# Rescheduling of the batch pipeline in the attention block: statistics, normalisation and weight quantization moved to other steps, x prefetched one batch further ahead, loop bounds and ring padding adjusted

A Trainium2 kernel in raw Bass, reviewed for correctness before it was run.

## The reference

~~~python
import numpy as np
import jax
import jax.numpy as jnp
def _softmax(x, axis=-1):
    return jax.nn.softmax(x, axis=axis)
def _gelu(x):
    return jax.nn.gelu(x, approximate=True)
def _silu(x):
    return jax.nn.silu(x)
def _sigmoid(x):
    return jax.nn.sigmoid(x)
def _layernorm(x, axis=-1, eps=1e-05):
    m = jnp.mean(x, axis=axis, keepdims=True)
    v = jnp.var(x, axis=axis, keepdims=True)
    return (x - m) / jnp.sqrt(v + eps)
def _scatter_add(tgt, idx, src, axis=0):
    return tgt.at[idx].add(src)
def _segment_sum(src, seg, n):
    return jax.ops.segment_sum(src, seg, n)
kernel_name = 'mk_seq_preln_d1_jaxref_r4_537309'
def setup_inputs(seed: int=0):
    np.random.seed(seed)
    _w = jnp.asarray
    def _L0_attn_setup():
        import jax, jax.numpy as jnp
        import numpy as np
        B, T, E, H = (2, 512, 256, 16)
        D = E // H
        key = jax.random.key(seed)
        k = jax.random.split(key, 6)
        return {'x': jax.random.normal(k[0], (B, T, E), dtype=jnp.float32), 'w_att_val': jax.random.normal(k[1], (H, D, D), dtype=jnp.float32) * (6.0 / D) ** 0.5, 'wv_w': jax.random.normal(k[2], (E, E), dtype=jnp.float32) * E ** (-0.5), 'wv_b': jnp.zeros((E,), dtype=jnp.float32), 'out_w': jax.random.normal(k[3], (E, E), dtype=jnp.float32) * E ** (-0.5), 'out_b': jnp.zeros((E,), dtype=jnp.float32)}
    _L0_attn_in = _L0_attn_setup()
    def _L0_ffn_setup():
        import jax, jax.numpy as jnp
        import numpy as np
        BLOCK = 16
        _GRID = jnp.array([0.0, 0.5, 1.0, 1.5, 2.0, 3.0, 4.0, 6.0], dtype=jnp.float32)
        _MID = jnp.array([0.25, 0.75, 1.25, 1.75, 2.5, 3.5, 5.0], dtype=jnp.float32)
        def fp4_quant_dequant(x):
            shape = x.shape
            xb = x.reshape(shape[:-1] + (shape[-1] // BLOCK, BLOCK))
            scale = jnp.max(jnp.abs(xb), axis=-1, keepdims=True) / 6.0
            scale = jnp.maximum(scale, jnp.float32(1e-12))
            xn = xb / scale
            idx = jnp.searchsorted(_MID, jnp.abs(xn))
            q = _GRID[idx] * jnp.sign(xn) * scale
            return q.reshape(shape)
        def fp4_linear(x, w):
            xq = fp4_quant_dequant(x)
            wq = fp4_quant_dequant(w)
            return jnp.einsum('bsk,nk->bsn', xq, wq)
        key = jax.random.key(seed)
        k1, k2, k3, k4 = jax.random.split(key, 4)
        H, I = (256, 704)
        x = jax.random.normal(k1, (4, 1024, H), dtype=jnp.float32)
        w_gate = jax.random.normal(k2, (I, H), dtype=jnp.float32) * 0.02
        w_up = jax.random.normal(k3, (I, H), dtype=jnp.float32) * 0.02
        w_down = jax.random.normal(k4, (H, I), dtype=jnp.float32) * 0.02
        return {'x': x, 'w_gate': w_gate, 'w_up': w_up, 'w_down': w_down}
    _L0_ffn_in = _L0_ffn_setup()
    _d = {'L0_attn_x': _L0_attn_in['x'], 'L0_attn_w_att_val': _L0_attn_in['w_att_val'], 'L0_attn_wv_w': _L0_attn_in['wv_w'], 'L0_attn_wv_b': _L0_attn_in['wv_b'], 'L0_attn_out_w': _L0_attn_in['out_w'], 'L0_attn_out_b': _L0_attn_in['out_b'], 'L0_ffn_w_gate': _L0_ffn_in['w_gate'], 'L0_ffn_w_up': _L0_ffn_in['w_up'], 'L0_ffn_w_down': _L0_ffn_in['w_down']}
    _x0 = _d['L0_attn_x']
    _d['L0_attn_x'] = jax.random.normal(jax.random.fold_in(jax.random.key(seed), 1), (16, 512, 256), dtype=_x0.dtype)
    del _x0
    return _d
def reference(L0_attn_x, L0_attn_w_att_val, L0_attn_wv_w, L0_attn_wv_b, L0_attn_out_w, L0_attn_out_b, L0_ffn_w_gate, L0_ffn_w_up, L0_ffn_w_down):
    def _L0_attn_ref(x, w_att_val, wv_w, wv_b, out_w, out_b):
        import jax, jax.numpy as jnp
        import numpy as np
        B, T, E, H = (2, 512, 256, 16)
        D = E // H
        b, t, e = x.shape
        h, d, _ = w_att_val.shape
        x_h = x.reshape(b, t, h, d).transpose(0, 2, 1, 3)
        xw = jnp.einsum('bhtd,hde->bhte', x_h, w_att_val)
        att = jnp.einsum('bhte,bhse->bhts', xw, x_h) / jnp.sqrt(jnp.asarray(d, x.dtype))
        att = jax.nn.softmax(att, axis=-1)
        vx = x @ wv_w.T + wv_b
        vx = vx.reshape(b, t, h, d).transpose(0, 2, 1, 3)
        o = jnp.einsum('bhts,bhsd->bhtd', att, vx)
        o = o.transpose(0, 2, 1, 3).reshape(b, t, e)
        return o @ out_w.T + out_b
    def _L0_ffn_ref(x, w_gate, w_up, w_down):
        import jax, jax.numpy as jnp
        import numpy as np
        BLOCK = 16
        _GRID = jnp.array([0.0, 0.5, 1.0, 1.5, 2.0, 3.0, 4.0, 6.0], dtype=jnp.float32)
        _MID = jnp.array([0.25, 0.75, 1.25, 1.75, 2.5, 3.5, 5.0], dtype=jnp.float32)
        def fp4_quant_dequant(x):
            shape = x.shape
            xb = x.reshape(shape[:-1] + (shape[-1] // BLOCK, BLOCK))
            scale = jnp.max(jnp.abs(xb), axis=-1, keepdims=True) / 6.0
            scale = jnp.maximum(scale, jnp.float32(1e-12))
            xn = xb / scale
            idx = jnp.searchsorted(_MID, jnp.abs(xn))
            q = _GRID[idx] * jnp.sign(xn) * scale
            return q.reshape(shape)
        def fp4_linear(x, w):
            xq = fp4_quant_dequant(x)
            wq = fp4_quant_dequant(w)
            return jnp.einsum('bsk,nk->bsn', xq, wq)
        gate = fp4_linear(x, w_gate)
        y = fp4_linear(x, w_up)
        h = jax.nn.silu(gate) * y
        return fp4_linear(h, w_down)
    x = L0_attn_x
    x = x + _L0_attn_ref(_layernorm(x, axis=-1), L0_attn_w_att_val, L0_attn_wv_w, L0_attn_wv_b, L0_attn_out_w, L0_attn_out_b)
    x = x + _L0_ffn_ref(_layernorm(x, axis=-1), L0_ffn_w_gate, L0_ffn_w_up, L0_ffn_w_down)
    return x
_drawn_inputs = setup_inputs
def setup_inputs(seed=0):
    import zlib
    import numpy as np
    out = dict(_drawn_inputs(seed))
    spreads = {'L0_attn_wv_b': (0.0, 0.1), 'L0_attn_out_b': (0.0, 0.1)}
    factors = {}
    for name, (base, spread) in spreads.items():
        noise = np.random.default_rng([zlib.crc32(name.encode()), seed]).standard_normal(out[name].shape)
        drawn = base * np.exp(spread * noise) if base else spread * noise
        out[name] = jnp.asarray(drawn.astype(out[name].dtype))
    for name, factor in factors.items():
        out[name] = (out[name] * factor).astype(out[name].dtype)
    return out
~~~

## The kernel before

This version passed the check below.

Parts that the change does not touch are left out, as marked.

~~~python
import concourse.bass as bass
from concourse import mybir
from contextlib import ExitStack
F32 = mybir.dt.float32
F32R = mybir.dt.float32r
ALU = mybir.AluOpType
ACT = mybir.ActivationFunctionType
AX = mybir.AxisListType
P = 128
B, T, E = 16, 512, 256
H, D = 16, 16
I = 704
TT = T // P
TILES = B * TT
HALVES = E // P
HH = H // HALVES
QUAD = 4
QUADS = H // QUAD
PAIRS = 2
ROWS = 2
BLK = 16
VW = 32
KM = 4 * D
STORES = (4 + 2) * 16
SLABS = 2 * I // P * HALVES + HALVES * ((I + P - 1) // P)
UNIT = 3
UNITS = B - 2
FK = [(k * P, min(P, I - k * P)) for k in range((I + P - 1) // P)]
CH = I // 2
SHIFT_MIN = 2.0 ** 22 + 2
TIE_DOWN = 1.0 - 2.0 ** -22
SCALE_MIN = 1e-12
EPS = 1e-5
# ... lines 34 to 52 left out
def build(nc, x, w_att, wv_w, wv_b, out_w, out_b, w_gate, w_up, w_down, out):
    def dram(name, shape, dt):
        return nc.dram_tensor(name, shape, dt, kind="Internal").ap()
# ... lines 56 to 61 left out
    with whole:
        def sb(name, shape, dt=F32, ctx=whole):
            return ctx.enter_context(nc.sbuf_tensor(name, shape, dt))
# ... lines 65 to 76 left out
        sems = {n: whole.enter_context(nc.semaphore(n)) for n in
# ... lines 78 to 116 left out
def first_block(nc, ctx, x, w_att, wv_w, wv_b, out_w, out_b,
                xn, splits, v_dense, stats, mean_var, rstd, minus_half, eps, ident, x_all, out_T, out_bias,
                x_rows, q_rows, sems, qw_cols, vw_T, v_bias, q_stack, x_stack):
    def sb(name, shape, dt=F32):
        return ctx.enter_context(nc.sbuf_tensor(name, shape, dt))
    def pb(name, shape):
        return ctx.enter_context(nc.psum_tensor(name, shape, F32))
    def sem(name):
        return ctx.enter_context(nc.semaphore(name))
# ... lines 126 to 147 left out
    TURNS = [([vw_dh[:, n, a * P:(a + 1) * P] for a in range(HALVES) for n in range(HALVES)],
              vw_T[:, :, :], (vw_ordered, HALVES)),
             ([ow[:, n, a * P:(a + 1) * P] for a in range(HALVES) for n in range(HALVES)],
              out_T[:, :, :], (ow_loaded, 16))]
    with nc.Block() as block:
        @block.sync
        def _(sp):
            def load_x(at, n, loaded):
                sp.dma_start(x_all[:, at * TT:(at + n) * TT, :],
                             x[at:at + n].rearrange("b (s p) e -> p (b s) e", p=P)).then_inc(loaded, 16)
            def store(a, dst, rows):
                for k, t in enumerate(rows):
                    sp.dma_start(dst[0:1, a, k].rearrange("o d h t -> (o d h) t"), t[:, a, :].bitcast(F32))\
                      .then_inc(stored[a], 16)
            load_x(0, 1, x_first)
            sp.dma_start(vw[:, :, :], wv_w.rearrange("(n p) e -> p n e", p=P)).then_inc(vw_loaded, 16)
            sp.dma_start(v_bias[:, :], wv_b.partition_broadcast(P)).then_inc(bias_loaded, 16)
            load_x(1, 1, x_second)
            sp.dma_start(ow[:, :, :], out_w.rearrange("(n p) e -> p n e", p=P)).then_inc(ow_loaded, 16)
            sp.dma_start(out_bias[:, :], out_b.partition_broadcast(P)).then_inc(bias_loaded, 16)
# ... lines 168 to 197 left out
        def _(act):
            def move(n):
                src, dst, _ = TURNS[n]
                act.wait_ge(turned, n + 1)
                rows = dst.shape[0]
                bank = turn_bank[n % 2][0:rows, 0:len(src), :]
                if len(dst.shape) == 2:
                    bank = bank.rearrange("p n t -> p (n t)")
                elif dst.shape[1] != len(src):
                    bank = bank.rearrange("p (a n) t -> p a (n t)", a=dst.shape[1])
                act.activation(dst, bank, ACT.Copy).then_inc(moved, 1)
# ... lines 209 to 217 left out
            for a in range(HALVES):
                act.wait_ge(q_made, a + 1)
                act.activation(qh[:, a, :], q_bank[a][:, :], ACT.Copy, scale=D ** -0.5).then_inc(qh_done, 1)
            move(1)
        @block.tensor
# ... lines 223 to 249 left out
        def _(dve):
            def statistics(d):
                wait(dve, mv_done, TT * d)
                for s in range(TT):
# ... lines 254 to 276 left out
            dve.wait_ge(x_first, 16)
            statistics(0)
            aggregate(0)
            normalize(0)
# ... lines 281 to 286 left out
            dve.wait_ge(x_second, 16)
            statistics(1)
            low_q(0)
            low_q(1)
# ... lines 291 to 297 left out
def attention_block(nc, ctx, x, max_rows, w_gate, w_up, w_down, slabs, slabs_kept,
# ... lines 299 to 301 left out
    def sb(name, shape, dt=F32):
        return ctx.enter_context(nc.sbuf_tensor(name, shape, dt))
    def pb(name, shape):
        return ctx.enter_context(nc.psum_tensor(name, shape, F32))
    def sem(name):
        return ctx.enter_context(nc.semaphore(name))
# ... lines 308 to 326 left out
    scores = [pb(f"scores{k}", [P, T]) for k in range(QUAD)]
    ring = [pb(f"ring{k}", [P, T]) for k in range(4)]
    stack_loaded = [sems[f"stack_loaded{g}"] for g in range(QUADS)]
    max_loaded = [sem(f"max_loaded{g}") for g in range(QUADS)]
# ... lines 331 to 335 left out
    STACK = ROWS * 3 * 16
# ... lines 337 to 345 left out
    w_copied, w_loaded, w_stored = sem("w_copied"), sem("w_loaded"), sem("w_stored")
    w_peak, w_scaled, w_inverted, w_tied, w_in_units, w_magnified, w_shifted, w_unshifted, w_quantized = (
        sem(n) for n in ("w_peak", "w_scaled", "w_inverted", "w_tied", "w_in_units", "w_magnified",
                         "w_shifted", "w_unshifted", "w_quantized"))
    LAST = B * QUADS - 1
    IN_STEP = {(0, 1): ("x0", "rows3"), (0, 3): ("q0", "x1", "turn0"), (1, 1): ("weights", "rows0"), (1, 3): ("v0", "turn1"),
               (2, 1): ("q1", "rows1"), (2, 3): ("proj0",), (3, 1): ("v1",), (3, 3): ("proj1", "rows2")}
    ALL = [kind for kinds in IN_STEP.values() for kind in kinds]
    PREPARE = ("x0", "q0", "x1", "q1", "v0", "v1")
    FINISH = ("rows3", "turn0", "turn1", "proj0", "proj1")
    BY_ACT = [kind for kind in ALL if kind[0] in "xqw" or kind[:4] == "turn"]
    BY_DVE = [kind for kind in ALL if kind not in BY_ACT]
    TILES_IN_RING = []
    for g in range(QUADS):
        for j in range(TT):
            TILES_IN_RING += [("max", g, QUAD * j + k) for k in range(QUAD)]
            if j % 2 == 0:
                TILES_IN_RING.append(("pv", g, j // 2))
            else:
                TILES_IN_RING += IN_STEP[g, j]
    TILES_IN_RING += [None] * (-len(TILES_IN_RING) % len(ring))
    AT = {tile: n for n, tile in enumerate(TILES_IN_RING) if tile}
    def bank(tile):
        return ring[AT[tile] % len(ring)]
    def stands(kind, b):
        if not isinstance(b, int):
            return True
        if b < 0 or b > B:
            return False
        return {0: kind not in FINISH and kind != "weights", B - 1: kind not in PREPARE and kind != "weights",
                B: kind in FINISH}.get(b, True)
    def use(kind, b, kinds=ALL):
        order = [k for k in kinds if stands(k, b)]
        if isinstance(b, int):
            before = sum(stands(k, n) for n in range(b) for k in kinds)
        else:
            before = len(kinds) * b - sum(not stands(k, 0) for k in kinds)
        return before + order.index(kind)
    def uses_before(b, kinds):
        if isinstance(b, int):
            return sum(stands(k, n) for n in range(b) for k in kinds)
        return len(kinds) * b - sum(not stands(k, 0) for k in kinds)
    def in_ring(tile, b):
        if tile is None:
            return False
        if isinstance(tile, str):
# ... lines 392 to 405 left out
    def room(tiles, b):
        counts, sample = {}, {}
        for tile in tiles:
            n, c, probe = AT[tile], b, b if isinstance(b, int) else 2
            while True:
                n -= len(ring)
                if n < 0:
                    n, c, probe = n + len(TILES_IN_RING), c - 1, probe - 1
                if isinstance(b, int) and c < -1:
                    break
                if in_ring(TILES_IN_RING[n], c):
                    semaphore, count = emptied(TILES_IN_RING[n], c)
                    size = emptied(TILES_IN_RING[n], probe)[1]
                    if semaphore not in counts or size > sample[semaphore]:
                        counts[semaphore], sample[semaphore] = count, size
                    break
        return list(counts.items())
    def prepared(c):
        return not isinstance(c, int) or c < B
    def quantizing(b):
        return not isinstance(b, int) or b < UNITS
    STATS = [(1, 0), (1, 1), (1, 2), (2, 0)]
    AGGREGATE = (2, 1)
    WEIGHTS = {(1, 0): "peak", (1, 1): "scale", (1, 2): "invert", (2, 0): "shift", (2, 1): "unshift"}
    POOL_STEP = {(0, 0): ("maxima", "values0", "halves", "x0"), (0, 1): ("values1",), (0, 3): ("values2",),
                 (1, 0): ("maxima", "q0", "values3"), (1, 1): ("halves", "x1"),
                 (1, 2): ("tie", "units"), (2, 0): ("maxima",),
                 (2, 1): ("halves",), (2, 2): ("deviation", "quantized"), (2, 3): ("q1",), (3, 0): ("maxima", "normal0"),
                 (3, 1): ("halves", "normal1"), (3, 2): ("normal2",), (3, 3): ("normal3",)}
    ZEROED = 2
    POOL_SET = ZEROED + 3 + ROWS + 2 * QUADS
    COPIES = 14
    def head_of(place):
        return 2 * (place % ROWS) + place // ROWS
    with nc.Block() as block:
        @block.gpsimd
        def _(pool):
            def fill(n, at, value):
                wait(pool, pool_set, n)
                pool.memset(at, value).then_inc(pool_set, 1)
                return n + 1
            def set_up():
# ... lines 448 to 459 left out
                return n
            def deviation(d):
                pool.wait_ge(mv_done, TT * (d + 1))
                wait(pool, xn_done, TT * d)
# ... lines 464 to 503 left out
            def normalize(d, s):
                if s == 0:
                    pool.wait_ge(rstd_done, d + 1)
                    pool.wait_ge(misc_ready, use("x1", d - 2) + 1)
                else:
                    pool.wait_ge(xn_done, TT * d + s)
# ... lines 510 to 516 left out
            def weights(task, b):
                if task == "tie":
                    pool.wait_ge(w_peak, b + 1)
                    pool.tensor_tensor(w_raw[:, :], w_raw[:, :], tie_down[:, :].broadcast_to([P, UNIT * P]), ALU.mult).then_inc(w_tied, 1)
                elif task == "units":
                    pool.wait_ge(w_tied, b + 1)
                    pool.wait_ge(w_inverted, b + 1)
                    pool.tensor_tensor(blocks(w_units[:, :]), blocks(w_raw[:, :]), spread(w_inverse[:, :], BLK),
                                       ALU.mult).then_inc(w_in_units, 1)
                else:
                    pool.wait_ge(w_unshifted, b + 1)
                    pool.tensor_tensor(blocks(w_level[:, :]), blocks(w_units[:, :]), spread(w_scale[:, :], BLK),
                                       ALU.mult).then_inc(w_quantized, 1)
            def batch(b):
                first = isinstance(b, int) and b == 0
                last = isinstance(b, int) and b == B - 1
                for g in range(QUADS):
                    for j in range(TT):
                        for task in POOL_STEP.get((g, j), ()):
                            if task == "maxima":
                                if not (last and g == 3):
                                    split_maxima(QUADS * b + g + 1, (g + 1) % QUADS, first and g == 0)
                            elif task[:6] == "values":
                                ready_values(b, int(task[6]), first)
                            elif task == "halves":
                                if not (first and g == 0):
                                    add_halves(QUADS * b + g - 1, (g - 1) % QUADS)
                            elif task in ("tie", "units", "quantized"):
                                if quantizing(b):
                                    weights(task, b)
                            elif task == "deviation":
                                if prepared(b + 2):
                                    deviation(b + 2)
                            elif task[:6] == "normal":
                                if prepared(b + 2):
                                    normalize(b + 2, int(task[6]))
                            elif prepared(b + 1):
                                split(task, b)
            pool.memset(w_turned[:, :], 0.0).then_inc(w_stored, 16)
            pool.wait_ge(pool_set, set_up())
            split_maxima(0, 0, True)
            batch(0)
            with pool.Fori(1, B - 2) as b:
                batch(b)
            batch(B - 2)
            batch(B - 1)
            add_halves(LAST, QUADS - 1)
        @block.sync
        def _(sp):
            def store(c, a, dst, name, rows):
                sp.wait_ge(x_low if name[0] == "x" else q_low, HALVES * (c - 1) + a + 1)
                for k, t in enumerate(rows):
                    sp.dma_start(dst[bass.ds(c, 1), a, k].rearrange("o d h t -> (o d h) t"),
                                 t[:, a, :].bitcast(F32)).then_inc(stored[a], 16)
            def store_half(c, a):
                store(c, a, x_rows, f"x{a}", (xh, xl, xl, xh))
                store(c, a, q_rows, f"q{a}", (qh, ql))
            def batch(b):
                last = isinstance(b, int) and b == B - 1
                for g in range(QUADS):
                    i = QUADS * b + g
                    if not last:
# ... lines 579 to 581 left out
                        load_stacks(sp, b + 1, g, x_stack, q_stack, x_rows, q_rows, stored, stack_loaded)
                        if g == 3 and quantizing(b + 1):
                            sp.wait_ge(w_quantized, b + 1)
                            load_weights(b + 1)
                        if g == 1 and stands("weights", b):
                            store_weights(b)
            def load_weights(b):
                sp.dma_start(w_raw[:, :].rearrange("p (s c) -> p s c", c=P),
                             slabs[bass.ds(UNIT * b, UNIT)].rearrange("s p c -> p s c")).then_inc(w_loaded, 16)
            def store_weights(b):
                sp.wait_ge(kept_used, use("weights", b, BY_ACT) + 1)
                sp.dma_start(slabs_kept[bass.ds(UNIT * (b - 1), UNIT)].rearrange("s p c -> p s c"),
                             w_turned[:, :].rearrange("p (s c) -> p s c", c=P)).then_inc(w_stored, 16)
            for g in range(2, QUADS):
                load_stacks(sp, 0, g, x_stack, q_stack, x_rows, q_rows, stored, stack_loaded)
            sp.wait_ge(w_copied, 16 * COPIES)
            load_weights(0)
            batch(0)
            with sp.Fori(1, B - 2) as b:
                batch(b)
            batch(B - 2)
            sp.wait_ge(sum_used, use("v1", B - 2, BY_DVE) + 1)
            gate_up_T, down_T = ffn_weights(xn, splits)
            sp.wait_ge(w_stored, 16 * (1 + UNITS))
            sp.wait_ge(w_loaded, 16 * (UNITS + 1))
            gate_up_kept = slabs_kept[0:2 * I // P * HALVES].rearrange("(r a) p c -> a p r c", a=HALVES)
            for a in range(HALVES):
                sp.dma_start(gate_up_T[:, a, :].rearrange("p (r c) -> p r c", c=P), gate_up_kept[a])\
                  .then_inc(ffn_loaded, 16)
            down_kept = slabs_kept[2 * I // P * HALVES:SLABS].rearrange("(n k) p c -> k p n c", n=HALVES)
            for k, (_, width) in enumerate(FK):
                sp.dma_start(down_T[k][0:width, :].rearrange("p (n c) -> p n c", c=P), down_kept[k, 0:width])\
                  .then_inc(ffn_loaded, 16)
            batch(B - 1)
            sp.wait_ge(ffn_loaded, 16 * (HALVES + len(FK)))
        @block.tensor
        def _(pe):
# ... lines 619 to 653 left out
            def prepare(kind, c):
# ... lines 655 to 662 left out
                else:
                    pe.wait_ge(kept_used, use("x1", c - 1, BY_ACT) + 1)
                    for half in range(2):
                        s = 2 * a + half
# ... lines 667 to 708 left out
            def quad(b, g, first, last):
# ... lines 710 to 712 left out
                for j in range(TT):
# ... lines 714 to 724 left out
                        weigh_values(b, g, False)
                    for kind in IN_STEP.get((g, j), ()):
                        if stands(kind, b):
                            other(kind, b)
            def batch(b):
                for g in range(QUADS):
                    quad(b, g, isinstance(b, int) and b == 0, isinstance(b, int) and b == B - 1)
            for g in range(2):
                for n in range(PAIRS * TT):
                    max_scores(-1, g + 2, n)
            pe.wait_ge(pool_set, POOL_SET)
            batch(0)
            with pe.Fori(1, B - 2) as b:
                batch(b)
            batch(B - 2)
            batch(B - 1)
            weigh_values(B, 0, True)
            for kind in [kind for kind in ALL if kind in FINISH]:
                other(kind, B)
        @block.scalar
        def _(act):
            def exponentials(i, j, start):
                for k in range(QUAD):
                    act.wait_ge(s_ready, QUAD * (TT * i + j) + k + 1)
                    if k == 0 and j % 2 == 0 and not start:
                        act.wait_ge(pv_done, 2 * (i - 1) + 1 + j // 2)
                    act.activation(probs[j][:, k, :], scores[k][:, :], ACT.Exp).then_inc(p_ready, 1)
# ... lines 752 to 765 left out
            def weight_magnitude(b):
                act.wait_ge(w_in_units, b + 1)
                act.activation(w_level[:, :], w_units[:, :], ACT.Abs, scale=2.0 ** 22).then_inc(w_magnified, 1)
            def keep(kind, c):
                a = int(kind[1])
# ... lines 771 to 774 left out
                else:
                    wait(act, q_low, HALVES * (c - 1) + a)
                    act.activation(raw_q[:, :], bank(kind)[:, :], ACT.Copy, scale=D ** -0.5).then_inc(kept_used, 1)
            def quad(b, g, first, last):
                i = QUADS * b + g
                for j in range(TT):
                    exponentials(i, j, first and g == 0)
                    if j == 0 and not (first and g == 0):
                        end_half(i - 1, (g - 1) % QUADS)
                    if j == 2:
                        begin_half(i, g)
                    for kind in IN_STEP.get((g, j), ()):
                        if stands(kind, b) and kind[:4] == "turn":
                            turn(kind, b)
                        if stands(kind, b) and kind[0] in "xq":
                            keep(kind, b + 1)
                        if stands(kind, b) and kind == "weights":
                            keep_weights(b)
                    if (g, j) == (1, 3) and quantizing(b):
                        weight_magnitude(b)
                    if j == 0 and not (last and g == 3):
                        store_maxima(i + 1, (g + 1) % QUADS)
                    if j == 1 and not (last and g == 3):
                        load_maxima(i + 1, (g + 1) % QUADS)
            def store_maxima(i, g):
                act.wait_ge(m_turned, i + 1)
                act.dma_start(max_rows[bass.ds(i, 1)].rearrange("o c r t -> (o r) c t"), max_turned[g % 2][:, :])\
                   .then_inc(max_stored, 16)
            def load_maxima(i, g):
                act.wait_ge(max_stored, 16 * (i + 1))
                if isinstance(i, int) and i < 2:
                    act.wait_ge(pool_set, ZEROED)
                rows = max_rows[bass.ds(i, 1)].rearrange("o (l h s) r t -> (o l) h (s r t)", l=2, h=QUAD)
                for m in range(ROWS):
                    act.dma_start(max_stack[g % 2][KM * m:KM * m + 2, :, :].bitcast(F32),
                                  rows[:, PAIRS * m:PAIRS * m + PAIRS, :]).then_inc(max_loaded[g], 16)
            def load_x(c):
                act.dma_start(x_all[:, bass.ds(TT * c, TT), :],
                             x[bass.ds(c, 1)].rearrange("o (s p) e -> p (o s) e", p=P)).then_inc(x_loaded, 16)
            def batch(b):
                if prepared(b + 2):
                    load_x(b + 2)
                for g in range(QUADS):
                    quad(b, g, isinstance(b, int) and b == 0, isinstance(b, int) and b == B - 1)
            def copy_weights():
                full, rest = I // P, I % P
                tiles = 2 * I // P
                gate_up = slabs[0:HALVES * tiles].rearrange("(r a) p c -> a p r c", a=HALVES)
                down = slabs[HALVES * tiles:SLABS].rearrange("(n k) p c -> n p k c", n=HALVES)
                filler = slabs[SLABS:].rearrange("(r a) p c -> a p r c", a=HALVES)
                for a in range(HALVES):
                    cols = slice(a * P, (a + 1) * P)
                    act.dma_start(gate_up[a][:, 0:full, :], w_gate[0:full * P, cols].rearrange("(r p) c -> p r c", p=P))\
                       .then_inc(w_copied, 16)
# ... lines 829 to 834 left out
                for n in range(HALVES):
                    act.dma_start(down[n][:, 0:full, :],
                                  w_down[n * P:(n + 1) * P, 0:full * P].rearrange("p (k c) -> p k c", c=P))\
                       .then_inc(w_copied, 16)
                last = down[:, :, full, :].rearrange("n p c -> p n c")
                part = w_down[:, full * P:I].rearrange("(n p) c -> p n c", p=P)
                act.dma_start(last[:, :, 0:rest], part).then_inc(w_copied, 16)
                act.dma_start(last[:, :, rest:P], part[:, :, 0:P - rest]).then_inc(w_copied, 16)
                for at, src, n in ((0, w_gate, full), (full, w_up, 1)):
                    for a in range(HALVES):
                        act.dma_start(filler[a][:, at:at + n],
                                      src[0:n * P, a * P:(a + 1) * P].rearrange("(r p) c -> p r c", p=P))                           .then_inc(w_copied, 16)
            copy_weights()
            store_maxima(0, 0)
            load_maxima(0, 0)
            batch(0)
            with act.Fori(1, B - 2) as b:
                batch(b)
            batch(B - 2)
            batch(B - 1)
            end_half(LAST, QUADS - 1)
            turn("turn0", B)
            turn("turn1", B)
        @block.vector
        def _(dve):
            def reduce_max(i, g, k):
                n, m = divmod(k, ROWS)
                p, s = divmod(n, TT)
                at = TT * (PAIRS * m + p) + s
                tile = bank(("max", (g - 2) % QUADS, k))
                dve.wait_ge(m_ready, QUAD * TT * i + k + 1)
                dve.tensor_reduce(neg_max[g % 2][:, at:at + 1], tile[:, :],
                                  AX.X, ALU.max, negate=True).then_inc(m_used, 1)
            def turn_maxima(i, g, start):
# ... lines 869 to 871 left out
                dve.transpose(max_turned[g % 2][:, :], max_cols[g % 2][:, :]).then_inc(m_turned, 1)
            def statistics(d, tiles):
                wait(dve, mv_done, TT * d)
                dve.wait_ge(x_loaded, 16 * (d - 1))
# ... lines 876 to 883 left out
            def weights(task, b):
                if task == "peak":
                    dve.wait_ge(w_loaded, 16 * (b + 1))
                    dve.tensor_reduce(w_scale[:, :], blocks(w_raw[:, :]), AX.X, ALU.max, apply_absolute_value=True)\
                       .then_inc(w_peak, 1)
                elif task == "scale":
                    dve.wait_ge(w_peak, b + 1)
                    dve.tensor_scalar(w_scale[:, :], w_scale[:, :], 1.0 / 6.0, SCALE_MIN, ALU.mult, ALU.max)\
                       .then_inc(w_scaled, 1)
                elif task in ("shift", "unshift"):
                    before, after = (w_magnified, w_shifted) if task == "shift" else (w_shifted, w_unshifted)
                    dve.wait_ge(before, b + 1)
                    dve.scalar_tensor_tensor(out=w_units[:, :], in0=w_level[:, :], scalar=SHIFT_MIN, in1=w_units[:, :],
# ... lines 897 to 930 left out
            def quad(b, g, first, last):
                i = QUADS * b + g
                ahead = not (last and g >= 2)
                turning = not (last and g == 3)
                norm = prepared(b + 2)
                for j in range(TT):
                    for s in range(TT):
                        if s == 2 and norm and (g, j) == AGGREGATE:
                            aggregate_waits(b + 2)
                        if ahead:
                            reduce_max(i + 2, (g + 2) % QUADS, TT * j + s)
                        if s == 2 and quantizing(b) and (g, j) in WEIGHTS:
                            weights(WEIGHTS[g, j], b)
                        if j == 0 and s == 3 and turning:
                            turn_maxima(i + 1, (g + 1) % QUADS, first and g == 0)
                        if s == 2 and norm and (g, j) == AGGREGATE:
                            aggregate()
                    for kind in IN_STEP.get((g, j), ()):
                        if stands(kind, b):
                            other(kind, b)
                    if norm and (g, j) in STATS:
                        statistics(b + 2, (STATS.index((g, j)),))
            def batch(b):
                for g in range(QUADS):
                    quad(b, g, isinstance(b, int) and b == 0, isinstance(b, int) and b == B - 1)
            for g in range(2):
                for k in range(QUAD * TT):
                    reduce_max(g, g, k)
                if g == 0:
                    turn_maxima(g, g, True)
            batch(0)
            with dve.Fori(1, B - 2) as b:
                batch(b)
            batch(B - 2)
            batch(B - 1)
            for kind in ("rows3", "proj0", "proj1"):
                other(kind, B)
def ffn_block(nc, ctx, x_all, ident, minus_half, eps, gate_up_T, down_T, out):
    def sb(name, shape, dt=F32):
        return ctx.enter_context(nc.sbuf_tensor(name, shape, dt))
    def pb(name, shape):
        return ctx.enter_context(nc.psum_tensor(name, shape, F32))
    def sem(name):
        return ctx.enter_context(nc.semaphore(name))
    def pair(name, shape, dt=F32):
        return [sb(f"{name}{u}", shape, dt) for u in range(2)]
# ... lines 977 to 980 left out
    gate = pair("gate", [P, 2, CH])
    h, hq, h_T = pair("h", [P, I]), pair("hq", [P, I]), pair("h_T", [P, len(FK), P])
    h_units, h_mag, h_level = pair("h_units", [P, I]), pair("h_mag", [P, I]), pair("h_level", [P, I])
    h_scale, h_inverse = pair("h_scale", [P, I // BLK]), pair("h_inverse", [P, I // BLK])
# ... lines 985 to 995 left out
    MOVES = 3
    S = 6
    ROUNDS = (-4, (1, TILES // 4 - 1), TILES + 2, 4)
    def exists(n):
        return not isinstance(n, int) or 0 <= n < TILES
    with nc.Block() as block:
        @block.gpsimd
        def _(pool):
            def deviation(n, u):
                pool.wait_ge(f_mv, n + 1)
                wait(pool, f_xn, n - 1)
# ... lines 1007 to 1009 left out
                pool.tensor_tensor(rstd[u][:, :], rstd[u][:, :], minus_half[:, 0:1], ALU.pow)\
                    .then_inc(f_rstd, 1)
            def scale_back(n, level, scale, out, step, freed, freed_by, done):
                pool.wait_ge(step, S * (n + 1))
                wait(pool, freed, freed_by)
                pool.tensor_tensor(blocks(out), blocks(level), spread(scale, BLK), ALU.mult).then_inc(done, 1)
            def body(n, u):
                if exists(n + 4):
                    deviation(n + 4, u)
                if exists(n):
                    scale_back(n, h_level[u][:, :], h_scale[u][:, :], hq[u][:, :], h_step,
# ... lines 1021 to 1026 left out
        def _(dve):
            def amax(n, src, scale, step, freed):
                wait(dve, freed, n - 1)
                dve.tensor_reduce(scale, blocks(src), AX.X, ALU.max, apply_absolute_value=True)\
                   .then_inc(step, 1)
            def scale_of(n, scale, step):
                dve.wait_ge(step, S * n + 1)
                dve.tensor_scalar(scale, scale, 1.0 / 6.0, SCALE_MIN, ALU.mult, ALU.max).then_inc(step, 1)
            def invert(n, scale, inverse, step):
                dve.wait_ge(step, S * n + 2)
                dve.reciprocal(inverse, scale).then_inc(step, 1)
            def in_units(n, src, inverse, units, step):
                dve.wait_ge(step, S * n + 3)
                dve.scalar_tensor_tensor(out=blocks(units), in0=blocks(src), scalar=TIE_DOWN,
                                         in1=spread(inverse, BLK), op0=ALU.mult, op1=ALU.mult)\
                   .then_inc(step, 1)
            def shift(n, mag, units, level, step, mag_done):
                dve.wait_ge(mag_done, n + 1)
                dve.scalar_tensor_tensor(out=level, in0=mag, scalar=SHIFT_MIN, in1=units,
                                         op0=ALU.max, op1=ALU.subtract).then_inc(step, 1)
            def unshift(n, mag, level, step):
                dve.wait_ge(step, S * n + 5)
                dve.scalar_tensor_tensor(out=level, in0=mag, scalar=SHIFT_MIN, in1=level,
                                         op0=ALU.max, op1=ALU.subtract).then_inc(step, 1)
            def body(n, u):
# ... lines 1052 to 1078 left out
                if has_x:
                    invert(m, xs[0], xs[1], x_step)
                if has_h:
                    invert(n, hs[0], hs[1], h_step)
                if has_h:
                    in_units(n, h[u][:, :], hs[1], hs[2], h_step)
# ... lines 1085 to 1093 left out
                if has_h:
                    shift(n, hs[3], hs[2], hs[4], h_step, h_mag_done)
                if has_stats and has_x:
                    dve.wait_ge(f_bn, n + 5)
                if has_x:
                    shift(m, xs[3], xs[2], xs[4], x_step, x_mag_done)
                if has_stats:
                    if not has_x:
                        dve.wait_ge(f_bn, n + 5)
                    dve.bn_aggr(mean_var[u][:, :], stats[u][:, :]).then_inc(f_mv, 1)
                if has_h:
                    unshift(n, hs[3], hs[4], h_step)
                if has_x:
                    unshift(m, xs[3], xs[4], x_step)
            rounds(dve, body, *ROUNDS)
        @block.scalar
        def _(act):
            def magnitude(n, units, mag, step, done):
                act.wait_ge(step, S * n + 4)
                act.activation(mag, units, ACT.Abs, scale=2.0 ** 22).then_inc(done, 1)
            def body(n, u):
                if exists(n - 1):
                    for k in range(2):
# ... lines 1117 to 1121 left out
                        a.then_inc(h_moved, 1)
                        if full < len(slices):
                            w = slices[-1][1]
                            act.activation(h_T[1 - u][0:w, 4 * k + full, :], h_bank[k][0:w, full, :],
# ... lines 1126 to 1141 left out
        def _(pe):
# ... lines 1143 to 1166 left out
            def down(n, u):
                wait(pe, y_added, n)
                for k, (at, width) in enumerate(FK):
                    if k % 4 == 0:
                        pe.wait_ge(h_moved, MOVES * n + (1 if k == 0 else MOVES))
                    m = pe.matmul(y_bank[:, :], h_T[u][0:width, k, :], down_T[k][0:width, :],
                                  start=(k == 0), stop=(k == len(FK) - 1))
                m.then_inc(y_made, 1)
            def body(n, u):
# ... lines 1176 to 1185 left out
        def _(sp):
            rows = out.rearrange("b (s p) e -> p (b s) e", p=P)
            with sp.Fori(0, TILES) as n:
                sp.wait_ge(y_added, n + 1)
                sp.dma_start(rows[:, bass.ds(n, 1), :], x_all[:, bass.ds(n, 1), :]).then_inc(stored, 16)
            sp.wait_ge(stored, 16 * TILES)
_INS = ['L0_attn_x', 'L0_attn_w_att_val', 'L0_attn_wv_w', 'L0_attn_wv_b', 'L0_attn_out_w', 'L0_attn_out_b',
        'L0_ffn_w_gate', 'L0_ffn_w_up', 'L0_ffn_w_down']
_OUTS = [((16, 512, 256), 'float32')]
def kernel(**inputs):
    import numpy as _np
    import concourse.bacc as _bacc
    from concourse import mybir as _mybir
    from concourse.bass_utils import run_bass_kernel_spmd as _run
    nc = _bacc.Bacc("TRN2", target_bir_lowering=False, num_devices=1)
    arrays, args = {}, []
    for name in _INS:
        a = _np.ascontiguousarray(inputs[name])
        arrays[f"in_{name}_dram"] = a
        args.append(nc.dram_tensor(f"in_{name}_dram", a.shape, _mybir.dt.from_np(a.dtype), kind="ExternalInput").ap())
    for i, (shape, dtype) in enumerate(_OUTS):
        dt = _mybir.dt.from_np(_np.dtype(dtype))
        args.append(nc.dram_tensor(f"out_{i}_dram", shape, dt, kind="ExternalOutput").ap())
    build(nc, *args)
    r = _run(nc, [arrays], core_ids=[0])
    got = tuple(r.results[0][f"out_{i}_dram"] for i in range(len(_OUTS)))
    return got[0]
~~~

## The change

The change spreads the side work of each attention batch more evenly over its sixteen steps. Layer-norm statistics for batch b+2 move to the first quad, so normalisation can run in the third quad, and the FP4 weight quantization moves later. To have x ready that early, ScalarE now loads batch b+3 at the start of batch b and loads batch 2 before the weight copies. The rolled loop therefore ends one batch earlier, with batch B-3 unrolled, and the ring's empty slot moves from the end of the list to just after step (0, 2).

~~~diff
--- before.py
+++ after.py
@@ -354,17 +354,20 @@
     PREPARE = ("x0", "q0", "x1", "q1", "v0", "v1")
     FINISH = ("rows3", "turn0", "turn1", "proj0", "proj1")
     BY_ACT = [kind for kind in ALL if kind[0] in "xqw" or kind[:4] == "turn"]
     BY_DVE = [kind for kind in ALL if kind not in BY_ACT]
+    IDLE_AFTER = (0, 2)
     TILES_IN_RING = []
     for g in range(QUADS):
         for j in range(TT):
             TILES_IN_RING += [("max", g, QUAD * j + k) for k in range(QUAD)]
             if j % 2 == 0:
                 TILES_IN_RING.append(("pv", g, j // 2))
+                if (g, j) == IDLE_AFTER:
+                    TILES_IN_RING.append(None)
             else:
                 TILES_IN_RING += IN_STEP[g, j]
-    TILES_IN_RING += [None] * (-len(TILES_IN_RING) % len(ring))
+    assert len(TILES_IN_RING) % len(ring) == 0
     AT = {tile: n for n, tile in enumerate(TILES_IN_RING) if tile}
     def bank(tile):
         return ring[AT[tile] % len(ring)]
     def stands(kind, b):
@@ -423,16 +426,15 @@
     def prepared(c):
         return not isinstance(c, int) or c < B
     def quantizing(b):
         return not isinstance(b, int) or b < UNITS
-    STATS = [(1, 0), (1, 1), (1, 2), (2, 0)]
-    AGGREGATE = (2, 1)
-    WEIGHTS = {(1, 0): "peak", (1, 1): "scale", (1, 2): "invert", (2, 0): "shift", (2, 1): "unshift"}
-    POOL_STEP = {(0, 0): ("maxima", "values0", "halves", "x0"), (0, 1): ("values1",), (0, 3): ("values2",),
-                 (1, 0): ("maxima", "q0", "values3"), (1, 1): ("halves", "x1"),
-                 (1, 2): ("tie", "units"), (2, 0): ("maxima",),
-                 (2, 1): ("halves",), (2, 2): ("deviation", "quantized"), (2, 3): ("q1",), (3, 0): ("maxima", "normal0"),
-                 (3, 1): ("halves", "normal1"), (3, 2): ("normal2",), (3, 3): ("normal3",)}
+    STATS = {(0, 2): (0, 1), (0, 3): (2, 3)}
+    AGGREGATE = (1, 2)
+    WEIGHTS = {(1, 3): "peak", (2, 0): "scale", (2, 1): "invert", (3, 0): "shift", (3, 1): "unshift"}
+    POOL_STEP = {(0, 0): ("maxima", "values0", "halves", "x0"), (0, 1): ("values1",), (0, 3): ("values2", "values3"),
+                 (1, 0): ("maxima", "q0"), (1, 1): ("halves", "x1"), (1, 3): ("deviation",), (2, 0): ("maxima", "normal0"),
+                 (2, 1): ("halves", "normal1"), (2, 2): ("tie", "units"), (2, 3): ("q1", "normal2"),
+                 (3, 0): ("maxima",), (3, 1): ("halves", "normal3"), (3, 2): ("quantized",)}
     ZEROED = 2
     POOL_SET = ZEROED + 3 + ROWS + 2 * QUADS
     COPIES = 14
     def head_of(place):
@@ -555,10 +557,11 @@
             pool.memset(w_turned[:, :], 0.0).then_inc(w_stored, 16)
             pool.wait_ge(pool_set, set_up())
             split_maxima(0, 0, True)
             batch(0)
-            with pool.Fori(1, B - 2) as b:
+            with pool.Fori(1, B - 3) as b:
                 batch(b)
+            batch(B - 3)
             batch(B - 2)
             batch(B - 1)
             add_halves(LAST, QUADS - 1)
         @block.sync
@@ -596,10 +599,11 @@
                 load_stacks(sp, 0, g, x_stack, q_stack, x_rows, q_rows, stored, stack_loaded)
             sp.wait_ge(w_copied, 16 * COPIES)
             load_weights(0)
             batch(0)
-            with sp.Fori(1, B - 2) as b:
+            with sp.Fori(1, B - 3) as b:
                 batch(b)
+            batch(B - 3)
             batch(B - 2)
             sp.wait_ge(sum_used, use("v1", B - 2, BY_DVE) + 1)
             gate_up_T, down_T = ffn_weights(xn, splits)
             sp.wait_ge(w_stored, 16 * (1 + UNITS))
@@ -733,10 +737,11 @@
                 for n in range(PAIRS * TT):
                     max_scores(-1, g + 2, n)
             pe.wait_ge(pool_set, POOL_SET)
             batch(0)
-            with pe.Fori(1, B - 2) as b:
+            with pe.Fori(1, B - 3) as b:
                 batch(b)
+            batch(B - 3)
             batch(B - 2)
             batch(B - 1)
             weigh_values(B, 0, True)
             for kind in [kind for kind in ALL if kind in FINISH]:
@@ -789,9 +794,9 @@
                         if stands(kind, b) and kind[0] in "xq":
                             keep(kind, b + 1)
                         if stands(kind, b) and kind == "weights":
                             keep_weights(b)
-                    if (g, j) == (1, 3) and quantizing(b):
+                    if (g, j) == (2, 3) and quantizing(b):
                         weight_magnitude(b)
                     if j == 0 and not (last and g == 3):
                         store_maxima(i + 1, (g + 1) % QUADS)
                     if j == 1 and not (last and g == 3):
@@ -811,10 +816,10 @@
             def load_x(c):
                 act.dma_start(x_all[:, bass.ds(TT * c, TT), :],
                              x[bass.ds(c, 1)].rearrange("o (s p) e -> p (o s) e", p=P)).then_inc(x_loaded, 16)
             def batch(b):
-                if prepared(b + 2):
-                    load_x(b + 2)
+                if prepared(b + 3):
+                    load_x(b + 3)
                 for g in range(QUADS):
                     quad(b, g, isinstance(b, int) and b == 0, isinstance(b, int) and b == B - 1)
             def copy_weights():
                 full, rest = I // P, I % P
@@ -843,14 +848,16 @@
                 for at, src, n in ((0, w_gate, full), (full, w_up, 1)):
                     for a in range(HALVES):
                         act.dma_start(filler[a][:, at:at + n],
                                       src[0:n * P, a * P:(a + 1) * P].rearrange("(r p) c -> p r c", p=P))                           .then_inc(w_copied, 16)
+            load_x(2)
             copy_weights()
             store_maxima(0, 0)
             load_maxima(0, 0)
             batch(0)
-            with act.Fori(1, B - 2) as b:
+            with act.Fori(1, B - 3) as b:
                 batch(b)
+            batch(B - 3)
             batch(B - 2)
             batch(B - 1)
             end_half(LAST, QUADS - 1)
             turn("turn0", B)
@@ -948,9 +955,9 @@
                     for kind in IN_STEP.get((g, j), ()):
                         if stands(kind, b):
                             other(kind, b)
                     if norm and (g, j) in STATS:
-                        statistics(b + 2, (STATS.index((g, j)),))
+                        statistics(b + 2, STATS[g, j])
             def batch(b):
                 for g in range(QUADS):
                     quad(b, g, isinstance(b, int) and b == 0, isinstance(b, int) and b == B - 1)
             for g in range(2):
@@ -958,10 +965,11 @@
                     reduce_max(g, g, k)
                 if g == 0:
                     turn_maxima(g, g, True)
             batch(0)
-            with dve.Fori(1, B - 2) as b:
+            with dve.Fori(1, B - 3) as b:
                 batch(b)
+            batch(B - 3)
             batch(B - 2)
             batch(B - 1)
             for kind in ("rows3", "proj0", "proj1"):
                 other(kind, B)
~~~

## The check

The check is the build for the chip, then a run in the instruction-level simulator with its race detector on. The run must end, and the outputs must be finite and agree with the reference within bounds. The ways it can end:

A. it passes
B. a data race: two accesses to the same memory (SBUF, PSUM or DRAM) that nothing orders, a PSUM bank conflict among them
C. a semaphore race: a wait that different increments can meet, or an increment or clear that is not ordered with a wait and can change what the wait sees
D. deadlock or hang: instructions wait on each other for ever, whether the build finds the cycle, the simulator stops, or the run times out
E. NaN or inf turns up in an output or on the way
F. wrong values: finite, but they differ from the reference by more than the check allows
G. a read of memory that was never written or still holds another tile's data, or an access out of bounds
H. the build refuses the kernel: no space, an operand or instruction that the hardware rules do not allow, or a check of the builder such as low-precision accumulation
I. the chip stops the program with an error

## The review, before the run

**PSUM ring.** There are 64 max tiles, 8 pv tiles and 15 other kinds, 87 in all. One `None` makes 88, so `assert len(TILES_IN_RING) % len(ring) == 0` holds. `bank`, `room` and `AT` all derive from the list, so writers and readers move together.

The symbolic trip b=1 treats `proj1` of batch 0 as present. That tile now precedes slot 2, whose real predecessor is max tile (3,12). The wait for slot 1 covers max tile (3,15), and PE issues in order, so slot 2 is safe.

**xn, mean_var, rstd.** `normal0` at (2,0) still waits for `misc_ready` of "x1", which PE reaches at (0,3). Aggregation at (1,2) precedes `deviation` at (1,3). The previous normalisation ends at (3,1) of the batch before. Safe.

**Weight chain.** The order is peak (1,3), scale (2,0), invert (2,1), tie and units (2,2), magnitude (2,3), shift (3,0), unshift (3,1), quantized (3,2). Each stage waits for its predecessor's semaphore. ScalarE overwrites `w_level` at (2,3), after `keep_weights` at (1,1) has followed PE's read. The reload of `w_raw` waits for `w_quantized`. Safe, with no cycle.

**x loads.** `load_x(2)` plus `load_x(b + 3)` for b=0..12 makes 14 loads, and d=15 waits for 16*14. The total fits.

Loads d and d+1 can now both be in flight on `x_loaded`, because nothing waits for load 2 before load 3 is issued. The wait `16 * (d - 1)` could then be met partly by the later load. The Trainium skill's DMA page warns against exactly this sharing. Earlier, statistics in batch b ordered the next load. A strict detector could report this as a semaphore race already in batch 0. One that treats a queue as completing in order would accept it, since ScalarE waits for later `max_stored` DMAs on the same queue.

**Weight loads on SyncE: the least trusted place.** `UNITS = B - 2` is 14. The load is guarded by `if g == 3 and quantizing(b + 1)`, and `quantizing` returns True for any symbolic argument.

- Before: `load_weights(0)` gives one load and batch(0) gives a second. The loop over b=1..13 gives 13 more, the last being a spare load of unit 14 that passes only because b is symbolic. That is 15 loads, so `w_loaded` reaches 240.
- After: `load_weights(0)` and batch(0) give two, and the loop over b=1..12 gives 12. In `batch(B - 3)` b is the integer 13, and `quantizing(14)` evaluates 14 < 14, which is False. `batch(B - 2)` adds none. That is 14 loads, so `w_loaded` stops at 224.

The unchanged `sp.wait_ge(w_loaded, 16 * (UNITS + 1))` after `batch(B - 2)` asks for 240. Only `load_weights` in the visible code increments this semaphore. SyncE stops there for ever. It never issues the FFN weight loads or `batch(B - 1)`, and the block cannot finish. No useful data is missing: unit 14 was a spare load, and the 14 real units are loaded, quantized and stored. Only the count is wrong.

`w_stored` still agrees: the memset gives 16 and the stores in batches 1..14 give 14*16, matching `16 * (1 + UNITS)`.

**Loop bounds.** All five engines use `Fori(1, B - 3)` followed by `batch(B - 3)`, so no engine is out of step. The integer form of `use` at 13 equals the symbolic form.

**Numerics, shapes, space.** Formulas, tile sizes and dtypes are unchanged.

Chances: A 3%, B 4%, C 27%, D 62%, E 1%, F 1%, G 1%, H 1%, I 0%.

Forecast: D

## The result

The version failed with a semaphore race.

~~~text
SemaphoreRace: DVE (I-5180) waits for semaphore $138 x_loaded >= 16, which can be met by Activation (I-3783) (incremented it to 16) and also by Activation (I-3804) (incremented it to 32): on hardware the wait may pass after either.
~~~

## The repair

A later version passed the same check. Against the failing version:

~~~diff
--- before.py
+++ after.py
@@ -50,19 +50,19 @@
             body(unroll * b + u, u % 2)
     for n in range(unroll * loop[1], last):
         body(n, n % 2)
 def build(nc, x, w_att, wv_w, wv_b, out_w, out_b, w_gate, w_up, w_down, out):
     def dram(name, shape, dt):
         return nc.dram_tensor(name, shape, dt, kind="Internal").ap()
     x_rows = dram("x_rows", [B, HALVES, 4, D, HH, T], F32)
     q_rows = dram("q_rows", [B, HALVES, 2, D, HH, T], F32)
     max_rows = dram("max_rows", [B * QUADS, 2 * QUAD * TT, TT, 32], F32)
-    slabs = dram("slabs", [UNITS * UNIT + 4, P, P], F32)
+    slabs = dram("slabs", [UNITS * UNIT, P, P], F32)
     slabs_kept = dram("slabs_kept", [UNITS * UNIT, P, P], F32)
     whole = ExitStack()
     with whole:
         def sb(name, shape, dt=F32, ctx=whole):
             return ctx.enter_context(nc.sbuf_tensor(name, shape, dt))
         x_all = sb("x_all", [P, TILES, E])
         ident = sb("ident", [P, P])
         xn = sb("xn", [P, TT, E])
         splits = sb("splits", [P, 4, HALVES, T], F32R)
@@ -430,19 +430,19 @@
     STATS = {(0, 2): (0, 1), (0, 3): (2, 3)}
     AGGREGATE = (1, 2)
     WEIGHTS = {(1, 3): "peak", (2, 0): "scale", (2, 1): "invert", (3, 0): "shift", (3, 1): "unshift"}
     POOL_STEP = {(0, 0): ("maxima", "values0", "halves", "x0"), (0, 1): ("values1",), (0, 3): ("values2", "values3"),
                  (1, 0): ("maxima", "q0"), (1, 1): ("halves", "x1"), (1, 3): ("deviation",), (2, 0): ("maxima", "normal0"),
                  (2, 1): ("halves", "normal1"), (2, 2): ("tie", "units"), (2, 3): ("q1", "normal2"),
                  (3, 0): ("maxima",), (3, 1): ("halves", "normal3"), (3, 2): ("quantized",)}
     ZEROED = 2
     POOL_SET = ZEROED + 3 + ROWS + 2 * QUADS
-    COPIES = 14
+    COPIES = 12
     def head_of(place):
         return 2 * (place % ROWS) + place // ROWS
     with nc.Block() as block:
         @block.gpsimd
         def _(pool):
             def fill(n, at, value):
                 wait(pool, pool_set, n)
                 pool.memset(at, value).then_inc(pool_set, 1)
                 return n + 1
@@ -601,19 +601,19 @@
             load_weights(0)
             batch(0)
             with sp.Fori(1, B - 3) as b:
                 batch(b)
             batch(B - 3)
             batch(B - 2)
             sp.wait_ge(sum_used, use("v1", B - 2, BY_DVE) + 1)
             gate_up_T, down_T = ffn_weights(xn, splits)
             sp.wait_ge(w_stored, 16 * (1 + UNITS))
-            sp.wait_ge(w_loaded, 16 * (UNITS + 1))
+            sp.wait_ge(w_loaded, 16 * UNITS)
             gate_up_kept = slabs_kept[0:2 * I // P * HALVES].rearrange("(r a) p c -> a p r c", a=HALVES)
             for a in range(HALVES):
                 sp.dma_start(gate_up_T[:, a, :].rearrange("p (r c) -> p r c", c=P), gate_up_kept[a])\
                   .then_inc(ffn_loaded, 16)
             down_kept = slabs_kept[2 * I // P * HALVES:SLABS].rearrange("(n k) p c -> k p n c", n=HALVES)
             for k, (_, width) in enumerate(FK):
                 sp.dma_start(down_T[k][0:width, :].rearrange("p (n c) -> p n c", c=P), down_kept[k, 0:width])\
                   .then_inc(ffn_loaded, 16)
             batch(B - 1)
@@ -791,18 +791,21 @@
                     for kind in IN_STEP.get((g, j), ()):
                         if stands(kind, b) and kind[:4] == "turn":
                             turn(kind, b)
                         if stands(kind, b) and kind[0] in "xq":
                             keep(kind, b + 1)
                         if stands(kind, b) and kind == "weights":
                             keep_weights(b)
                     if (g, j) == (2, 3) and quantizing(b):
                         weight_magnitude(b)
+                    if (g, j) == (1, 0) and prepared(b + 3):
+                        act.wait_ge(bn_done, TT * (b + 3))
+                        load_x(b + 3)
                     if j == 0 and not (last and g == 3):
                         store_maxima(i + 1, (g + 1) % QUADS)
                     if j == 1 and not (last and g == 3):
                         load_maxima(i + 1, (g + 1) % QUADS)
             def store_maxima(i, g):
                 act.wait_ge(m_turned, i + 1)
                 act.dma_start(max_rows[bass.ds(i, 1)].rearrange("o c r t -> (o r) c t"), max_turned[g % 2][:, :])\
                    .then_inc(max_stored, 16)
             def load_maxima(i, g):
@@ -811,20 +814,18 @@
                     act.wait_ge(pool_set, ZEROED)
                 rows = max_rows[bass.ds(i, 1)].rearrange("o (l h s) r t -> (o l) h (s r t)", l=2, h=QUAD)
                 for m in range(ROWS):
                     act.dma_start(max_stack[g % 2][KM * m:KM * m + 2, :, :].bitcast(F32),
                                   rows[:, PAIRS * m:PAIRS * m + PAIRS, :]).then_inc(max_loaded[g], 16)
             def load_x(c):
                 act.dma_start(x_all[:, bass.ds(TT * c, TT), :],
                              x[bass.ds(c, 1)].rearrange("o (s p) e -> p (o s) e", p=P)).then_inc(x_loaded, 16)
             def batch(b):
-                if prepared(b + 3):
-                    load_x(b + 3)
                 for g in range(QUADS):
                     quad(b, g, isinstance(b, int) and b == 0, isinstance(b, int) and b == B - 1)
             def copy_weights():
                 full, rest = I // P, I % P
                 tiles = 2 * I // P
                 gate_up = slabs[0:HALVES * tiles].rearrange("(r a) p c -> a p r c", a=HALVES)
                 down = slabs[HALVES * tiles:SLABS].rearrange("(n k) p c -> n p k c", n=HALVES)
                 filler = slabs[SLABS:].rearrange("(r a) p c -> a p r c", a=HALVES)
                 for a in range(HALVES):
@@ -839,22 +840,22 @@
                               w_up[0:P - rest, :].rearrange("p (a c) -> p a c", c=P)).then_inc(w_copied, 16)
                 for n in range(HALVES):
                     act.dma_start(down[n][:, 0:full, :],
                                   w_down[n * P:(n + 1) * P, 0:full * P].rearrange("p (k c) -> p k c", c=P))\
                        .then_inc(w_copied, 16)
                 last = down[:, :, full, :].rearrange("n p c -> p n c")
                 part = w_down[:, full * P:I].rearrange("(n p) c -> p n c", p=P)
                 act.dma_start(last[:, :, 0:rest], part).then_inc(w_copied, 16)
                 act.dma_start(last[:, :, rest:P], part[:, :, 0:P - rest]).then_inc(w_copied, 16)
-                for at, src, n in ((0, w_gate, full), (full, w_up, 1)):
-                    for a in range(HALVES):
-                        act.dma_start(filler[a][:, at:at + n],
-                                      src[0:n * P, a * P:(a + 1) * P].rearrange("(r p) c -> p r c", p=P))                           .then_inc(w_copied, 16)
+                for a in range(HALVES):
+                    n = (UNITS * UNIT - SLABS) // HALVES
+                    act.dma_start(filler[a], w_gate[0:n * P, a * P:(a + 1) * P].rearrange("(r p) c -> p r c", p=P))\
+                       .then_inc(w_copied, 16)
             load_x(2)
             copy_weights()
             store_maxima(0, 0)
             load_maxima(0, 0)
             batch(0)
             with act.Fori(1, B - 3) as b:
                 batch(b)
             batch(B - 3)
             batch(B - 2)
~~~

## Which parts matter

Each of these was run through the same check:

- only the part of the repair at lines 59 to 59 (from `slabs = dram("slabs", [UNITS * UNIT + 4, P, P], F32)`) of the failing version: was refused by the build ("IndexError: slice (Some(0), Some(5), None) for dimension 1 is out of range [0, 4] for [128, 4, 128] /   line 94, in build: attention_block(nc, ctx, x, max_rows, w_gate, w_up, w_down, slabs, slabs_kept, **tiles) /   line 749, in attention_block: @block.scalar")
- only the part of the repair at lines 439 to 439 (from `COPIES = 14`) of the failing version: failed with a semaphore race ("SemaphoreRace: SP (I-852) waits for semaphore $162 w_copied >= 192, which can be met by Activation (I-3784) (incremented it to 16), Activation (I-3785) (incremented it to 32), Activation (I-3786) (incremented it to 48), Activation (I-3787) (incremented it to 64), Activation (I-3788) (incremented it to 80), Activation (I-3789) (incremented it to 96), Activation (I-3790) (incremented it to 112), Activation (I-3791) (incremented it to 128), Activation (I-3792) (incremented it to 144), Activation (I-3793) (incremented it to 160), Activation (I-3794) (increme")
- only the part of the repair at lines 820 to 821 (from `if prepared(b + 3):`) of the failing version: deadlocked ("DeadlockException: Deadlock detected! / simulate(): machine quiescent with 5 timeline(s) still parked — deadlock: /   core 0 I-1890: parked on SemWait { wait: SyncWait { sync_type: semaphore, id: 148, ant_name: Some("m_used"), wait_mode: sem_ge_reg, wait_value: None, wait_reg: Some("PE_tmp_1887") }, receive_overhead_ns: 12 }")
- only the part of the repair at lines 848 to 851 (from `for at, src, n in ((0, w_gate, full), (full, w_up, 1)):`) of the failing version: was refused by the build ("AssertionError: in_.size() = 65536, out.size() = 98304 in_.shape = (128, 4, 128), out.shape = (128, 6, 128) /   line 94, in build: attention_block(nc, ctx, x, max_rows, w_gate, w_up, w_down, slabs, slabs_kept, **tiles) /   line 749, in attention_block: @block.scalar")
- the repair without its part at lines 59 to 59 (from `slabs = dram("slabs", [UNITS * UNIT + 4, P, P], F32)`) of the failing version: was refused by the build ("AssertionError: in_.size() = 65536, out.size() = 98304 in_.shape = (128, 4, 128), out.shape = (128, 6, 128) /   line 94, in build: attention_block(nc, ctx, x, max_rows, w_gate, w_up, w_down, slabs, slabs_kept, **tiles) /   line 749, in attention_block: @block.scalar")
- the repair without its part at lines 439 to 439 (from `COPIES = 14`) of the failing version: deadlocked ("DeadlockException: Deadlock detected! / simulate(): machine quiescent with 7 timeline(s) still parked — deadlock: /   core 0 I-1469: parked on SemWait { wait: SyncWait { sync_type: semaphore, id: 109, ant_name: Some("stack_loaded0"), wait_mode: sem_ge_imm, wait_value: Some(192), wait_reg: None }, receive_overhead_ns: 12 }")

## Why

**The fault.** All loads of x by ScalarE count on one semaphore, `x_loaded`, and the change lets two of them be in flight before the wait for the first.

The lines are `load_x(2)` before `copy_weights()`, `load_x(b + 3)` at the head of `batch(b)`, and `STATS = {(0, 2): (0, 1), (0, 3): (2, 3)}`. The reader is `dve.wait_ge(x_loaded, 16 * (d - 1))` in `statistics`, called with d = b + 2.

In batch 0, d is 2, so DVE waits for 16. `load_x(2)` raises the count to 16 and `load_x(3)` to 32. ScalarE issues `load_x(3)` at the head of batch 0, with no wait on `x_loaded` and none on DVE's statistics for batch 2. Increments of either load can therefore help meet DVE's wait.

The numbers in the message fit. I-3783 is followed in another run by w_copied increments that start at I-3784, and `load_x(2)` stands directly before `copy_weights()`. After 14 copies come the wait and DMA of `store_maxima(0, 0)`, then the two waits and two DMAs of `load_maxima(0, 0)`. The next number is 3804, the load of batch 3. This assumes one number per instruction.

The pattern recurs: in each batch b up to B - 4, nothing shown makes the issue of load b + 3 follow the wait for load b + 2. In the passing version load b + 3 came only in batch b + 1. DVE had by then passed its step (1, 0) of batch b, and its later `m_used` increments feed the ring that PE and then ScalarE depend on. Some PE lines of that chain are left out.

**What removes it.** The repair deletes the load at the batch head. It issues it at ScalarE's step (1, 0), after `act.wait_ge(bn_done, TT * (b + 3))`.

The lines that increment `bn_done` are left out. If each tile's statistics add one, as the count suggests, the wait means that the statistics of batch b + 2 are finished. DVE's wait for that load has then passed. On that reading at most one load on `x_loaded` is outstanding, so this is a cure and not a silencing.

The deletion and the insertion belong together. The deletion alone deadlocked: no load after batch 2 is issued, so DVE stops in `statistics(3, ...)`. The insertion alone was not run.

**Lines that do not concern the message.** The `slabs` size, `COPIES` and the filler copy drop the spare weight unit, and must agree with each other.
- The new size alone leaves (42 - 34) / 2 = 4 filler rows per half, while the old copy asks for 0:5.
- The new filler copy with the old size offers 4 rows for 6.
- `COPIES = 12` alone waits for 192 among 14 copies, which is a race on `w_copied`.
- The repair without it waits for 224 when 12 copies give 192, which deadlocked.

Dropping all three together was not run.

**A second fault, by count only.** The failing version makes 14 weight loads, 224 on `w_loaded`, yet waits for `16 * (UNITS + 1)` = 240. The repair asks for `16 * UNITS`. SyncE stands there after `batch(B - 2)`, far behind the race in batch 0, and the race is what the run reported. No run isolates this line. The smallest repair the evidence supports is the two x parts plus this line (not run).

## On a chip

Yes, it could do harm. The Trainium skill's page "DMA: Bandwidth & Descriptors" says that with two DMAs in flight on one semaphore, early engine completions of the later one can fill the count before the earlier has landed, so the statistics could read stale x. The earlier load is issued well ahead here, so it would probably be rare (no chip run shown); by the count above, the `w_loaded` wait, whose increments fall 16 short, would also hang a chip (not run).

## The review in hindsight

The review described the failing fault exactly: "Loads d and d+1 can now both be in flight on `x_loaded`", and that a report could come "already in batch 0". It still chose D.

The step that went wrong is "One that treats a queue as completing in order would accept it, since ScalarE waits for later `max_stored` DMAs on the same queue." That took in-order completion as a live possibility. The Trainium skill's DMA page denies it: completion is not FIFO per issuing engine, and a later DMA's full count says nothing about those engines of an earlier one that the later one did not use. The wait in `load_maxima` therefore cannot be taken as proof that x has landed.

The second lapse is order of failure. The suspected hang stands after `batch(B - 2)`, while the shared wait is reached in batch 0 under a race detector that the check names. With both faults believed, the earlier one had to be the forecast.

The `w_loaded` count of 224 against 240 is sound arithmetic. The repair's change to `16 * UNITS` agrees with it, though no run isolates it.

## What to carry to other kernels

When a prefetch moves one trip earlier, or its consumer moves within the trip, list the issue of load n + 1 and the wait for load n in code order. If nothing makes the issue follow that wait, and load n can still be in flight when load n + 1 is issued, a shared counting semaphore is a race, whichever queue carries both loads. Let the issuer wait on a sign that the consumer has passed, at a place after the consumer's step, or give each load in flight its own semaphore. When a review finds two faults, place both in execution order, because the first one reached is the likelier to name the failure.
